# Rebalancing the weight-delta accumulations between the last layer-0 group and the first layer-1 tile, with GpSimd start-up work reordered

A Trainium2 kernel in raw Bass, reviewed for correctness before it was run.

## The reference

~~~python
import numpy as np
import jax
import jax.numpy as jnp
def _softmax(x, axis=-1):
    return jax.nn.softmax(x, axis=axis)
def _gelu(x):
    return jax.nn.gelu(x, approximate=True)
def _silu(x):
    return jax.nn.silu(x)
def _sigmoid(x):
    return jax.nn.sigmoid(x)
def _layernorm(x, axis=-1, eps=1e-05):
    m = jnp.mean(x, axis=axis, keepdims=True)
    v = jnp.var(x, axis=axis, keepdims=True)
    return (x - m) / jnp.sqrt(v + eps)
def _scatter_add(tgt, idx, src, axis=0):
    return tgt.at[idx].add(src)
def _segment_sum(src, seg, n):
    return jax.ops.segment_sum(src, seg, n)
kernel_name = 'mk_cond_resid_d4_seqx_r4_c0a7e5'
def setup_inputs(seed: int=0):
    np.random.seed(seed)
    _w = jnp.asarray
    def _rec_inputs():
        import jax
        import jax.numpy as jnp
        _rk = jax.random.key(seed)
        x = -0.000125 + 0.9999 * jax.random.normal(jax.random.fold_in(_rk, 1), (32, 64, 1024), jnp.float32)
        _lenS = 64 - jax.random.randint(jax.random.fold_in(_rk, 7), (32,), 0, max(1, 64 // 4) + 1, jnp.int32)
        _lenS2 = 64 - jax.random.randint(jax.random.fold_in(_rk, 8), (32,), 0, max(1, 64 // 4) + 1, jnp.int32)
        itok_B_0_23 = jax.random.randint(jax.random.fold_in(_rk, 11), (32,), 0, 24, jnp.int32)
        itok_B_0_7 = jax.random.randint(jax.random.fold_in(_rk, 12), (32,), 0, 8, jnp.int32)
        itok_B_0_31 = jax.random.randint(jax.random.fold_in(_rk, 13), (32,), 0, 32, jnp.int32)
        condB_scale = 0.000342416 + 0.0128191 * jax.random.normal(jax.random.fold_in(_rk, 14), (32,), jnp.float32)
        itok_Bx4096x4096_0_255 = jax.random.randint(jax.random.fold_in(_rk, 15), (32, 1024, 1024), 0, 64, jnp.int32)
        condB_wscale = jax.random.uniform(jax.random.fold_in(_rk, 16), (32,), jnp.float32, 0.0, 0.00091742)
        itok_Bx4096_0_255 = jax.random.randint(jax.random.fold_in(_rk, 18), (32, 1024), 0, 64, jnp.int32)
        condB_bscale = jax.random.uniform(jax.random.fold_in(_rk, 19), (32,), jnp.float32, 0.0, 0.000800939)
        return (x, itok_B_0_23, itok_B_0_7, itok_B_0_31, condB_scale, itok_Bx4096x4096_0_255, condB_wscale, itok_Bx4096_0_255, condB_bscale, _lenS)
    x, itok_B_0_23, itok_B_0_7, itok_B_0_31, condB_scale, itok_Bx4096x4096_0_255, condB_wscale, itok_Bx4096_0_255, condB_bscale, _lenS = _rec_inputs()
    def _L0_cond_setup():
        import jax, jax.numpy as jnp
        import numpy as np
        R = 16
        ALPHA = 32
        SCALING = ALPHA / R
        SLOTS = 32
        IN_F = 1024
        OUT_F = 1024
        B, T = (8, 256)
        key = jax.random.key(seed)
        k1, k2, k3, k4, k5, k6 = jax.random.split(key, 6)
        x = jax.random.normal(k1, (B, T, IN_F), dtype=jnp.float32)
        adapter_mapping = jax.random.randint(k2, (B,), 0, SLOTS, dtype=jnp.int32)
        W = jax.random.normal(k3, (OUT_F, IN_F), dtype=jnp.float32) * 0.02
        b = jax.random.normal(k4, (OUT_F,), dtype=jnp.float32) * 0.02
        lora_As = jax.random.normal(k5, (SLOTS, IN_F, R), dtype=jnp.float32) * 0.02
        lora_Bs = jax.random.normal(k6, (SLOTS, R, OUT_F), dtype=jnp.float32) * 0.02
        return {'x': x, 'adapter_mapping': adapter_mapping, 'W': W, 'b': b, 'lora_As': lora_As, 'lora_Bs': lora_Bs}
    _L0_cond_all = _L0_cond_setup()
    _L0_cond_in = {k: v for k, v in _L0_cond_all.items() if k in ('W', 'b', 'lora_As', 'lora_Bs')}
    del _L0_cond_all
    def _L1_cond_setup():
        import jax, jax.numpy as jnp
        import numpy as np
        TOP_K = 2
        LANG_BIAS = 5.0
        SCALING = 32.0 / 16.0
        LANGUAGE_PAD_ID = -1
        key = jax.random.key(seed)
        ks = jax.random.split(key, 6)
        B, T, D, O, E, R = (4, 512, 1024, 1024, 8, 16)
        x = jax.random.normal(ks[0], (B, T, D), dtype=jnp.float32)
        language_ids = jax.random.randint(ks[1], (B,), 0, E).astype(jnp.int64)
        W = jax.random.normal(ks[2], (O, D), dtype=jnp.float32) * (1.0 / np.sqrt(D))
        Wr = jax.random.normal(ks[3], (E, D), dtype=jnp.float32) * (1.0 / np.sqrt(D))
        A = jax.random.normal(ks[4], (E, R, D), dtype=jnp.float32) * (1.0 / np.sqrt(D))
        Bm = jax.random.normal(ks[5], (O, R), dtype=jnp.float32) * 0.0
        Bm = jnp.broadcast_to(Bm, (E, O, R)) + jax.random.normal(ks[5], (E, O, R), dtype=jnp.float32) * 0.02
        return {'x': x, 'language_ids': language_ids, 'W': W, 'Wr': Wr, 'A': A, 'B': Bm}
    _L1_cond_all = _L1_cond_setup()
    _L1_cond_in = {k: v for k, v in _L1_cond_all.items() if k in ('W', 'Wr', 'A', 'B')}
    del _L1_cond_all
    def _L2_cond_setup():
        import jax, jax.numpy as jnp
        import numpy as np
        S, C, D = (32, 64, 64)
        B, T = (64, 1024)
        key = jax.random.key(seed)
        k_x, k_w, k_s = jax.random.split(key, 3)
        x = jax.random.normal(k_x, (B, C, T), dtype=jnp.float32)
        subjects = jax.random.randint(k_s, (B,), 0, S, dtype=jnp.int64)
        std = float(np.sqrt(2.0 / (C + D)))
        weights = jax.random.normal(k_w, (S, C, D), dtype=jnp.float32) * std * (1.0 / np.sqrt(C))
        biases = jnp.zeros((S, 1, D), dtype=jnp.float32)
        return {'x': x, 'subjects': subjects, 'weights': weights, 'biases': biases}
    _L2_cond_all = _L2_cond_setup()
    _L2_cond_in = {k: v for k, v in _L2_cond_all.items() if k in ('weights', 'biases')}
    del _L2_cond_all
    def _L3_cond_setup():
        import jax, jax.numpy as jnp
        import numpy as np
        key = jax.random.key(seed)
        ks = jax.random.split(key, 10)
        N, OUT, IN = (8, 1024, 1024)
        B, S = (8, 512)
        return {'x': jax.random.normal(ks[0], (B, S, IN), dtype=jnp.float32), 'weight': jax.random.normal(ks[1], (OUT, IN), dtype=jnp.float32) * 0.02, 'bias': jax.random.normal(ks[2], (OUT,), dtype=jnp.float32) * 0.02, 'scale': jax.random.normal(ks[3], (N,), dtype=jnp.float32) * 0.01, 'wq': jax.random.randint(ks[4], (N, OUT, IN), 0, 64, dtype=jnp.int32), 'wscale': jax.random.uniform(ks[5], (N,), dtype=jnp.float32) * 0.001, 'wzp': jax.random.randint(ks[6], (N,), 0, 64, dtype=jnp.int32), 'bq': jax.random.randint(ks[7], (N, OUT), 0, 64, dtype=jnp.int32), 'bscale': jax.random.uniform(ks[8], (N,), dtype=jnp.float32) * 0.001, 'bzp': jax.random.randint(ks[9], (N,), 0, 64, dtype=jnp.int32)}
    _L3_cond_all = _L3_cond_setup()
    _L3_cond_in = {k: v for k, v in _L3_cond_all.items() if k in ('weight', 'bias')}
    del _L3_cond_all
    return {'x': x, 'itok_B_0_23': itok_B_0_23, 'itok_B_0_7': itok_B_0_7, 'itok_B_0_31': itok_B_0_31, 'condB_scale': condB_scale, 'itok_Bx4096x4096_0_255': itok_Bx4096x4096_0_255, 'condB_wscale': condB_wscale, 'itok_Bx4096_0_255': itok_Bx4096_0_255, 'condB_bscale': condB_bscale, '_lenS': _lenS, 'L0_cond_W': _L0_cond_in['W'], 'L0_cond_b': _L0_cond_in['b'], 'L0_cond_lora_As': _L0_cond_in['lora_As'], 'L0_cond_lora_Bs': _L0_cond_in['lora_Bs'], 'L1_cond_W': _L1_cond_in['W'], 'L1_cond_Wr': _L1_cond_in['Wr'], 'L1_cond_A': _L1_cond_in['A'], 'L1_cond_B': _L1_cond_in['B'], 'L2_cond_weights': _L2_cond_in['weights'], 'L2_cond_biases': _L2_cond_in['biases'], 'L3_cond_weight': _L3_cond_in['weight'], 'L3_cond_bias': _L3_cond_in['bias']}
def reference(x, itok_B_0_23, itok_B_0_7, itok_B_0_31, condB_scale, itok_Bx4096x4096_0_255, condB_wscale, itok_Bx4096_0_255, condB_bscale, _lenS, L0_cond_W, L0_cond_b, L0_cond_lora_As, L0_cond_lora_Bs, L1_cond_W, L1_cond_Wr, L1_cond_A, L1_cond_B, L2_cond_weights, L2_cond_biases, L3_cond_weight, L3_cond_bias):
    import jax
    import jax.numpy as jnp
    def _L0_cond_ref(x, adapter_mapping, W, b, lora_As, lora_Bs):
        import jax, jax.numpy as jnp
        import numpy as np
        R = 16
        ALPHA = 32
        SCALING = ALPHA / R
        SLOTS = 32
        IN_F = 1024
        OUT_F = 1024
        B, T = (8, 256)
        base_out = jnp.einsum('bti,oi->bto', x, W) + b
        A = lora_As[adapter_mapping]
        Bm = lora_Bs[adapter_mapping]
        lora_h = jnp.einsum('bti,bir->btr', x, A)
        lora_out = jnp.einsum('btr,bro->bto', lora_h, Bm)
        return base_out + lora_out * SCALING
    def _L1_cond_ref(x, language_ids, W, Wr, A, B):
        import jax, jax.numpy as jnp
        import numpy as np
        TOP_K = 2
        LANG_BIAS = 5.0
        SCALING = 32.0 / 16.0
        LANGUAGE_PAD_ID = -1
        base = jnp.einsum('btd,od->bto', x, W)
        E = Wr.shape[0]
        logits = jnp.einsum('btd,ed->bte', x.astype(jnp.float32), Wr.astype(jnp.float32))
        expert_targets = language_ids
        valid = expert_targets >= 0
        tgt = jnp.where(valid, expert_targets, 0)
        bias = jax.nn.one_hot(tgt, E, dtype=logits.dtype) * LANG_BIAS
        bias = jnp.where(valid[:, None], bias, 0.0)
        logits = logits + bias[:, None, :]
        topw, topi = jax.lax.top_k(logits, TOP_K)
        weights = jax.nn.softmax(topw, axis=-1)
        gates = jnp.sum(jax.nn.one_hot(topi, E, dtype=weights.dtype) * weights[..., None], axis=-2)
        gates = gates.astype(x.dtype)
        h = jnp.einsum('btd,erd->bter', x, A)
        lora_out = jnp.einsum('bter,bte,eor->bto', h, gates, B)
        return base + SCALING * lora_out
    def _L2_cond_ref(x, subjects, weights, biases):
        import jax, jax.numpy as jnp
        import numpy as np
        S, C, D = (32, 64, 64)
        B, T = (64, 1024)
        w = weights[subjects]
        b = biases[subjects]
        out = jnp.einsum('bct,bcd->bdt', x, w)
        return out + jnp.transpose(b, (0, 2, 1))
    def _L3_cond_ref(x, weight, bias, scale, wq, wscale, wzp, bq, bscale, bzp):
        import jax, jax.numpy as jnp
        import numpy as np
        f32 = jnp.float32
        dW = jnp.einsum('i,ijk->jk', scale * wscale, wq.astype(f32)) + jnp.dot(scale, wzp.astype(f32))
        W = weight + dW
        db = jnp.einsum('i,ij->j', scale * bscale, bq.astype(f32)) + jnp.dot(scale, bzp.astype(f32))
        b = bias + db
        return jnp.einsum('bsi,oi->bso', x, W) + b
    x = x + _L0_cond_ref(x, itok_B_0_23, L0_cond_W, L0_cond_b, L0_cond_lora_As, L0_cond_lora_Bs)
    x = x + _L1_cond_ref(x, itok_B_0_7, L1_cond_W, L1_cond_Wr, L1_cond_A, L1_cond_B)
    x = x + _L2_cond_ref(x, itok_B_0_31, L2_cond_weights, L2_cond_biases)
    x = x + _L3_cond_ref(x, L3_cond_weight, L3_cond_bias, condB_scale, itok_Bx4096x4096_0_255, condB_wscale, _lenS, itok_Bx4096_0_255, condB_bscale, _lenS)
    return x
_drawn_inputs = setup_inputs
def setup_inputs(seed=0):
    import zlib
    import numpy as np
    out = dict(_drawn_inputs(seed))
    spreads = {'L2_cond_biases': (0.0, 0.1)}
    factors = {'condB_wscale': 64.0,
     'condB_bscale': 64.0,
     'L0_cond_b': 8.0,
     'L1_cond_Wr': 7.153,
     'L3_cond_weight': 8.0,
     'L3_cond_bias': 64.0}
    for name, (base, spread) in spreads.items():
        noise = np.random.default_rng([zlib.crc32(name.encode()), seed]).standard_normal(out[name].shape)
        drawn = base * np.exp(spread * noise) if base else spread * noise
        out[name] = jnp.asarray(drawn.astype(out[name].dtype))
    for name, factor in factors.items():
        out[name] = (out[name] * factor).astype(out[name].dtype)
    return out
~~~

## The kernel before

This version passed the check below.

Parts that the change does not touch are left out, as marked.

~~~python
from contextlib import ExitStack
import concourse.bass as bass
from concourse import mybir
F32 = mybir.dt.float32
F32R = mybir.dt.float32r
I32 = mybir.dt.int32
U32 = mybir.dt.uint32
ALU = mybir.AluOpType
ACT = mybir.ActivationFunctionType
AX_X = mybir.AxisListType.X
ds = bass.ds
P = 128
BATCH, SEQ, D = 32, 64, 1024
T = BATCH * SEQ
KT = D // P
TT = T // P
GT = 256
NG = T // GT
GB = GT // SEQ
R = 16
NE = 8
ER = NE * R
AW = ER + NE
NB = 512
NQ = 32
HB = 4
HALF = HB * P
RING = 4
UP_Q = NQ * HB
# ... lines 30 to 35 left out
LANG_BIAS = 5.0
SCALING = 2.0
assert L0_Q + L1_UP * 2 * L1_QT == UP_Q and L0_Q + TT * (L1_QT + L3_QT) == 2 * UP_Q
def program(nc, x, scale, wscale, bscale, len_s, slot_id, lang_id, subj_id, wq, bq,
            W0, b0, lora_A, lora_B, W1, Wr, A1, B1, w2, bias2, W3, b3, y):
    w3_upper = nc.dram_tensor("w3_upper", (HALF, D), F32, kind="Internal").ap()
# ... lines 42 to 45 left out
    with ExitStack() as ctx:
        def sb(name, shape, dt=F32, where=ctx):
            return where.enter_context(nc.sbuf_tensor(name, shape, dt))
        def sem(name):
            return ctx.enter_context(nc.semaphore(name))
# ... lines 51 to 72 left out
        ps = ctx.enter_context(nc.psum_tensor("ps", [P, 8, NB], F32))
# ... lines 74 to 104 left out
        class Prep:
# ... lines 106 to 121 left out
            def transpose(self, i, pair):
                rows = self.rows[:, i % self.slots, :]
                for k in range(KT):
                    src = rows[:, k::KT] if self.strided else rows[:, k * P:(k + 1) * P]
                    last = nc.tensor.transpose(banks(2 * pair)[:, k * P:(k + 1) * P], src, ident[:])
                last.then_inc(self.tp, 1)
# ... lines 128 to 139 left out
        def split_x1_hi(it, d):
            if not (isinstance(it, int) and it == 0 and d == 0):
                nc.scalar.wait_ge(base_mm, it * 2 + d)
            nc.scalar.activation(x1_hi[:, d, :, :], act[:, :, ds(it * 2 * P + d * P, P)], ACT.Copy)\
              .then_inc(x1_hi_d, 1)
        def split_x1_lo(eng, it, d):
            eng.wait_ge(x1_hi_d, it * 2 + (d + 1))
            eng.tensor_tensor(x1_lo[:, d, :, :], act[:, :, ds(it * 2 * P + d * P, P)],
                              x1_hi[:, d, :, :].bitcast(F32), ALU.subtract).then_inc(x1_lo_d, 1)
        CUTS = (0, 388, 776, AW + D)
        PIECES = [(CUTS[i], CUTS[i + 1], max(CUTS[i], AW)) for i in range(3)]
# ... lines 151 to 164 left out
        GS = 11
# ... lines 166 to 190 left out
            nc.vector.tensor_tensor(g_w[:, 1:2], g_w[:, 0:1], e_gap[:], ALU.mult).then_inc(gs, 1)
            step(8)
            for i in range(2):
                last = nc.vector.tensor_scalar(g_one[:, i, :], iota8[:], top_f[:, i:i + 1], g_w[:, i:i + 1],
                                               ALU.is_equal, ALU.mult)
            last.then_inc(gs, 1)
            step(9)
            nc.vector.tensor_tensor(gate[:, :, 0], g_one[:, 0, :], g_one[:, 1, :], ALU.add).then_inc(gs, 1)
            step(10)
            nc.vector.tensor_tensor(hg.rearrange("p (e r) -> p e r", e=NE),
                                    ps[:, 3 * d, 0:ER].rearrange("p (e r) -> p e r", e=NE),
                                    gate[:].to_broadcast([P, NE, R]), ALU.mult).then_inc(gs, 1)
        def l1_piece(d, i, ks=range(KT)):
            c0, c1, f = PIECES[i]
            xh, xl = x1_hi[:, d, :, :], x1_lo[:, d, :, :]
            for k in ks:
                for n, (a, b) in enumerate(((xh, w_hi), (xl, w_hi), (xh, w_lo))):
                    last = nc.tensor.matmul(ps[:, 3 * d + i, 0:c1 - c0], a[:, k, :], b[:, k, c0:c1],
                                            start=(k == 0 and n == 0),
                                            stop=(i == 0 and k == KT - 1 and n == 2))
            return last
        with ExitStack() as ph:
            A_raw = sb("A_raw", [P, GB, KT * R], F32, ph)
            xT_hi = x_hi[:].rearrange("p (k t) -> p k t", k=KT)
            xT_lo = x_lo[:].rearrange("p (k t) -> p k t", k=KT)
            A_hi = w_hi[:, :, 0:P]
            A_lo = w_lo[:, :, 0:P]
            B_st = sb("B_st", [P, D], F32R, ph)
            h_hi = sb("h_hi", [P, GT], F32R, ph)
            h_lo = sb("h_lo", [P, GT], F32R, ph)
            consts = h_own[:].rearrange("p b s -> p (b s)")
            scale_bc, wscale_bc, len_bc, len_f, lang_bc = (consts[:, n * NQ:(n + 1) * NQ] for n in range(5))
            len_bc, lang_bc = len_bc.bitcast(I32), lang_bc.bitcast(I32)
            lang_tt = sb("lang_tt", [P, TT, 1], F32, ph)
            same = sb("same", [P, 2 * GB], F32, ph)
            PAIRS = KT // 2
            HBANK = 6
            Y = [(4, 5, 7)[o % 3] for o in range(KT)]
            x_ld = [sem(f"x_ld{d}") for d in range(2)]
            A_ld, B_ld = sem("A_ld"), sem("B_ld")
            consts_ld, rows_ld = sem("consts_ld"), sem("rows_ld")
            len_d = sem("len_d")
            cst = sem("cst")
            dve_s = sem("dve_s")
            A_hi_d, A_lo_d, B_hi_d, B_lo_d = sem("A_hi_d"), sem("A_lo_d"), sem("B_hi_d"), sem("B_lo_d")
            xtp = sem("xtp")
            xhi_d, xlo_d = sem("xhi_d"), sem("xlo_d")
            x_used = sem("x_used")
            h_mm, h_own_d, h_hi_d, h_lo_d = sem("h_mm"), sem("h_own_d"), sem("h_hi_d"), sem("h_lo_d")
            w3_s0 = sem("w3_s0")
            y_mm = sem("y_mm")
            prep0 = Prep("w0", stage, RING, strided=True)
            PAIR0 = (2, 0, 1, 0, 1, 0, 1, 0)
            prep1 = Prep("w1", rows_in, 2)
            SEQ1 = ("A", 0, 1, 2, 3, 4, 5, 6, "R", 7, "B")
            PAIR1 = (0, 1, 0, 1, 0, 1, 0, 1, 3, 2, 3)
            ITEM_R, ITEM_B = SEQ1.index("R"), SEQ1.index("B")
            B1_raw = B_raw[:].rearrange("p (e j r) -> p e j r", e=NE, j=KT)
            b_by_j = rows_in[:, ITEM_B % 2, :].rearrange("p (j e r) -> p j e r", j=KT, e=NE)
            b1_ld, b_perm = sem("b1_ld"), sem("b_perm")
            LG = NG - 1
            ADDS1 = (3, 1, 2, 2, 2, 2, 2, 1, 1, 0)
            assert sum(ADDS1) == L0_QG + RING
            block = ph.enter_context(nc.Block())
            @block.sync
            def _(sp):
                def load_x(g):
                    for d in range(2):
                        sp.dma_start(rows_in[:, d, :], x_rows[ds(g * GT + d * P, P), :]).then_inc(x_ld[d], 16)
                def load_adapters(g):
                    for b in range(GB):
                        s = sp.value_load(slot_row[0:1, ds(g * GB + b, 1)], min_val=0, max_val=lora_A.shape[0] - 1)
                        sp.dma_start(A_raw[:, b, :], lora_A_v[ds(s, 1), :, :].rearrange("a p n -> p (a n)"))\
                          .then_inc(A_ld, 16)
                        for copy in range(2):
                            r0 = copy * GB * R + b * R
                            sp.dma_start(B_raw[r0:r0 + R, :], lora_B[ds(s, 1), :, :].rearrange("a r n -> (a r) n"))\
                              .then_inc(B_ld, 16)
                def load_w0(n):
                    if n >= RING:
                        sp.wait_ge(prep0.tp, n - RING + 1)
                    prep0.load(sp, n, W0[n * P:(n + 1) * P, :])
                load_x(0)
                for n in range(4):
                    load_w0(n)
                sp.wait_ge(rows_ld, 48)
                load_adapters(0)
                load_w0(4)
                load_w0(5)
                sp.dma_start(w3_sum[:], W3[0:HALF, :].rearrange("(b p) n -> p b n", p=P)).then_inc(w3_ld, 16)
                load_w0(6)
                load_w0(7)
                sp.wait_ge(xtp, PAIRS)
                load_x(1)
                sp.wait_ge(A_lo_d, 1)
                sp.wait_ge(B_lo_d, 1)
                load_adapters(1)
                for b in range(RING):
                    sp.wait_ge(prep0.tp, KT - RING + b + 1)
                    load_q(sp, b, 0, 0)
                stream_q(sp, 0, L0_QG, L0_N0, range(RING, 10), 0)
                sp.wait_ge(xtp, 2 * PAIRS)
                load_x(2)
                stream_q(sp, 0, L0_QG, L0_N0, range(10, L0_QG), 0)
                with sp.Fori(1, LG - 1) as g:
                    stream_q(sp, g, L0_QG, L0_N0, range(5), 0)
                    sp.wait_ge(A_lo_d, g + 1)
                    sp.wait_ge(B_lo_d, g + 1)
                    load_adapters(g + 1)
                    stream_q(sp, g, L0_QG, L0_N0, range(5, 10), 0)
                    sp.wait_ge(xtp, g * PAIRS + 2 * PAIRS)
                    load_x(g + 2)
                    stream_q(sp, g, L0_QG, L0_N0, range(10, L0_QG), 0)
                stream_q(sp, LG - 1, L0_QG, L0_N0, range(5), 0)
                sp.wait_ge(A_lo_d, LG)
                sp.wait_ge(B_lo_d, LG)
                load_adapters(LG)
                stream_q(sp, LG - 1, L0_QG, L0_N0, range(5, 10), 0)
                sp.wait_ge(xtp, NG * PAIRS)
                free_q = 0
                for i, what in enumerate(SEQ1):
                    if i >= 2:
                        sp.wait_ge(prep1.tp, i - 1)
# ... lines 314 to 319 left out
                    if i == 1:
                        stream_q(sp, LG - 1, L0_QG, L0_N0, range(10, L0_QG), 0)
                    if i >= 1:
                        more_q = min(ADDS1[i - 1], L0_QG + RING - free_q)
                        stream_q(sp, LG, L0_QG, L0_N0, range(free_q, free_q + more_q), 0)
                        free_q += more_q
                    if i == 1:
# ... lines 327 to 330 left out
            def _(pool):
# ... lines 332 to 376 left out
                for i, what in enumerate(SEQ1):
                    if isinstance(what, int):
                        prep1.add_identity(pool, i, what)
            @block.scalar
            def _(act_e):
# ... lines 382 to 398 left out
                def split_x(g):
                    for j in range(PAIRS):
                        act_e.wait_ge(xtp, g * PAIRS + (j + 1))
                        if not (isinstance(g, int) and g == 0):
                            act_e.wait_ge(x_used, (g - 1) * PAIRS + (j + 1))
                        nc.scalar.activation(xT_hi[:, 2 * j:2 * j + 2, :].rearrange("p k t -> p (k t)"),
# ... lines 405 to 439 left out
                end_of_group(0)
                with act_e.Fori(1, LG) as g:
                    split_h(g)
                    for o in range(5):
                        out(g, o)
                    end_of_group(g)
                def w1_high(i):
# ... lines 447 to 451 left out
                    elif i == ITEM_B:
                        act_e.wait_ge(prep1.tp, i + 1)
                        nc.scalar.activation(b1_hi[:].rearrange("q (p j) -> q j p", j=KT), tiles(2 * PAIR1[i]),
                                             ACT.Copy, scale=SCALING).then_inc(prep1.hi, 1)
                    else:
                        prep1.high(i, PAIR1[i], 0 if i == 0 else AW + SEQ1[i] * P)
                split_h(LG)
                w1_high(0)
                w1_high(1)
                out(LG, 0)
                out(LG, 1)
                for o in range(2, KT):
                    w1_high(o)
                    out(LG, o)
                act_e.wait_ge(y_out, 2 + KT)
                split_x1_hi(0, 0)
# ... lines 468 to 472 left out
            def _(pe):
# ... lines 474 to 483 left out
                def adapters(g):
                    pe.wait_ge(A_lo_d, g + 1)
                    for k in range(KT):
                        if k % 2 == 0:
                            pe.wait_ge(xlo_d, g * PAIRS + (k // 2 + 1))
                        for n, (a, b) in enumerate(((A_hi, xT_hi), (A_lo, xT_hi), (A_hi, xT_lo))):
                            last = nc.tensor.matmul(ps[:, HBANK, 0:GT], a[:, k, :], b[:, k, :],
                                                    start=(k == 0 and n == 0), stop=(k == KT - 1 and n == 2))
                    last.then_inc(h_mm, 1)
                def base(g, o):
                    pe.wait_ge(y_out, g * KT + (o + 1 if o < 2 else o))
                    cols = slice(AW + o * P, AW + (o + 1) * P)
                    for k in range(KT):
                        for n, (a, b) in enumerate(((w_hi, xT_hi), (w_lo, xT_hi), (w_hi, xT_lo))):
                            last = nc.tensor.matmul(ps[:, Y[o], 0:GT], a[:, k, cols], b[:, k, :],
                                                    start=(k == 0 and n == 0), stop=False)
                        if o == KT - 1 and k % 2:
                            last.then_inc(x_used, 1)
                def lora(o):
# ... lines 503 to 529 left out
                for o in range(2, KT):
# ... lines 531 to 535 left out
                    if o == 5:
                        pe.wait_ge(prep0.lo, KT)
                        transpose_x(1)
                with pe.Fori(1, LG) as g:
                    adapters(g)
                    base(g, 0)
# ... lines 542 to 550 left out
                def w1_transpose(i):
# ... lines 552 to 555 left out
                    elif pair >= 2:
                        pe.wait_ge(y_out, LG * KT + 2 + (6 if pair == 3 else KT))
                    if what == "R":
                        prep1.arrived(pe, i)
# ... lines 560 to 566 left out
                    elif what == "B":
                        pe.wait_ge(b_perm, 1)
                    else:
                        pe.wait_ge(prep1.ident, what + 1)
                    prep1.transpose(i, pair)
                adapters(LG)
                base(LG, 0)
                w1_transpose(0)
                base(LG, 1)
                w1_transpose(1)
                wait_h(LG)
                lora(0)
                lora(1)
                for o in range(2, KT):
                    w1_transpose(o)
                    base(LG, o)
                    lora(o)
                w1_transpose(ITEM_R)
# ... lines 585 to 591 left out
            def _(dve):
# ... lines 593 to 605 left out
                    nc.vector.tensor_tensor(h_lo[:], h_own[:].rearrange("p b s -> p (b s)"), h_hi[:].bitcast(F32),
                                            ALU.subtract).then_inc(h_lo_d, 1)
                def add(g, a, b):
                    add_q(g, L0_QG, L0_N0, range(a, b), 0)
                def w0_low(n):
                    prep0.low(n, PAIR0[n], AW + n * P)
                split_x(0)
                for n in range(3):
                    w0_low(n)
                dve.wait_ge(consts_ld, 64)
                nc.vector.tensor_tensor(coef[:], scale_bc, wscale_bc, ALU.mult).then_inc(dve_s, 1)
                half = P // 2
                nc.vector.tensor_copy(lang_tt[0:half, :, 0], lang_bc[0:half, 0::2]).then_inc(dve_s, 1)
                nc.vector.tensor_copy(lang_tt[half:P, :, 0], lang_bc[half:P, 1::2]).then_inc(dve_s, 1)
                dve.wait_ge(len_d, 1)
                nc.vector.tensor_tensor(len_f, len_f, scale_bc, ALU.mult).then_inc(dve_s, 1)
                dve.wait_ge(dve_s, 4)
                nc.vector.reduce_sum(s0[:], len_f, AX_X).then_inc(dve_s, 1)
                w0_low(3)
                dve.wait_ge(cst, 7)
                dve.wait_ge(dve_s, 5)
                own_h(0)
                nc.vector.tensor_tensor(lang_bias[:], lang_tt[:].to_broadcast([P, TT, NE]),
                                        iota8[:].rearrange("p (a e) -> p a e", a=1).to_broadcast([P, TT, NE]),
                                        ALU.is_equal).then_inc(dve_s, 1)
                low_h(0)
                dve.wait_ge(dve_s, 6)
                nc.vector.tensor_scalar(lang_bias[:], lang_bias[:], LANG_BIAS, None, ALU.mult).then_inc(dve_s, 1)
                w0_low(4)
                w0_low(5)
                dve.wait_ge(w3_ld, 16)
                for b in range(HB):
                    nc.vector.tensor_scalar(w3_sum[:, b, :], w3_sum[:, b, :], s0[:, 0:1], None, ALU.add)\
                      .then_inc(w3_s0, 1)
                w0_low(6)
                dve.wait_ge(w3_s0, HB)
                add(0, RING, RING + 1)
                w0_low(7)
                add(0, RING + 1, 10)
                split_x(1)
                add(0, 10, L0_QG)
                with dve.Fori(1, LG) as g:
                    add(g, 0, 2)
                    own_h(g)
                    add(g, 2, 3)
                    low_h(g)
                    add(g, 3, 10)
                    split_x(g + 1)
                    add(g, 10, L0_QG)
                def w1_low(i):
                    if i == ITEM_R:
                        prep1.low(i, PAIR1[i], ER, NE)
                    elif i == ITEM_B:
                        dve.wait_ge(prep1.hi, i + 1)
                        perm = "q (p j) -> q j p"
                        nc.vector.scalar_tensor_tensor(
                            out=b1_lo[:].rearrange(perm, j=KT), in0=tiles(2 * PAIR1[i]), scalar=SCALING,
                            in1=b1_hi[:].bitcast(F32).rearrange(perm, j=KT),
                            op0=ALU.mult, op1=ALU.subtract).then_inc(prep1.lo, 1)
                    else:
                        prep1.low(i, PAIR1[i], 0 if i == 0 else AW + SEQ1[i] * P)
                add(LG, 0, 2)
                own_h(LG)
                add(LG, 2, ADDS1[0])
                low_h(LG)
                added = ADDS1[0]
                for i in range(KT):
                    w1_low(i)
                    add(LG, added, added + ADDS1[i + 1])
                    added += ADDS1[i + 1]
                split_x1_lo(dve, 0, 0)
                for i in (ITEM_R, ITEM_R + 1):
                    w1_low(i)
                gating(0, 0, lambda j: None)
                w1_low(ITEM_B)
        with ExitStack() as l1:
            w2_bd = sb("w2_bd", [P, 2, P], F32, l1)
            bias_bc = sb("bias_bc", [P, 2, 1, P], F32, l1)
            hg_hi = sb("hg_hi", [P, P], F32R, l1)
            hg_lo = sb("hg_lo", [P, P], F32R, l1)
            OUT2 = 6
            hgt, y1_mm, l2_mm = (sem(n) for n in ("hgt", "y1_mm", "l2_mm"))
            hg_hi_d, hg_lo_d = sem("hg_hi_d"), sem("hg_lo_d")
            prep3 = Prep("w3", stage, RING)
            w2_zero, w2_ld = sem("w2_zero"), [sem(f"w2_ld{d}") for d in range(2)]
            w2_d = sem("w2_d")
            block = l1.enter_context(nc.Block())
            @block.sync
            def _(sp):
                per, n0 = 2 * L1_QT, L0_Q
                last = TT // 2 - 1
                with sp.Fori(0, L1_UP - 1) as it:
                    stream_q(sp, it, per, n0, range(per), 0)
                stream_q(sp, L1_UP - 1, per, n0, range(per - RING), 0)
                for b in range(HB):
                    sp.wait_ge(sum_done, UP_Q + b + 1)
                    sp.dma_start(w3_upper[b * P:(b + 1) * P, :], w3_sum[:, b, :]).then_inc(up_st[b], 16)
                    stream_q(sp, L1_UP - 1, per, n0, [per - RING + b], 1)
                with sp.Fori(L1_UP, last) as it:
                    stream_q(sp, it, per, n0, range(per), 1)
                stream_q(sp, last, per, n0, range(per - RING), 1)
                for b in range(HB):
                    sp.wait_ge(up_st[b], 16)
                    sp.wait_ge(sum_done, L0_Q + TT * L1_QT + b + 1)
                    prep3.load(sp, b, w3_upper[b * P:(b + 1) * P, :])
            @block.gpsimd
            def _(pool):
                def load(it, d):
                    for c in range(2):
                        s = pool.value_load(subj_row[0:1, ds(it * 4 + (2 * d + c), 1)], min_val=0,
                                            max_val=w2.shape[0] - 1)
                        part = slice(c * SEQ, (c + 1) * SEQ)
                        pool.dma_start(w2_bd[part, d, part], w2[ds(s, 1), :, :].rearrange("a c n -> (a c) n"))\
                            .then_inc(w2_ld[d], 16)
                        pool.dma_start(bias_bc[:, d, 0, part],
                                       bias2[ds(s, 1), :, :].rearrange("a b n -> (a b) n").to_broadcast([P, SEQ]))\
                            .then_inc(w2_ld[d], 16)
                def tile(it, d):
                    pool.wait_ge(w2_ld[d], it * 64 + 64)
                    nc.gpsimd.tensor_tensor(w2_bd[:, d, :], w2_bd[:, d, :], ident[:], ALU.add).then_inc(w2_d, 1)
                def reload(it, d):
                    pool.wait_ge(x3_out, it * 2 + d)
                    load(it, d)
                nc.gpsimd.memset(w2_bd[:], 0.0).then_inc(w2_zero, 1)
                pool.wait_ge(w2_zero, 1)
                load(0, 0)
                load(0, 1)
                split_x1_lo(pool, 0, 1)
                tile(0, 0)
                tile(0, 1)
                split_x1_lo(pool, 1, 0)
                last = TT // 2 - 1
                with pool.Fori(1, last) as it:
                    reload(it, 0)
                    split_x1_lo(pool, it, 1)
                    tile(it, 0)
                    reload(it, 1)
                    split_x1_lo(pool, it + 1, 0)
                    tile(it, 1)
                reload(last, 0)
                split_x1_lo(pool, last, 1)
                tile(last, 0)
                reload(last, 1)
                tile(last, 1)
            @block.scalar
            def _(act_e):
                def tile(it, d, nxt):
                    n1 = d + 1
                    if nxt:
                        split_x1_hi(*nxt)
                    if not (isinstance(it, int) and it == 0 and d == 0):
                        exp_gap(it, d)
                    act_e.wait_ge(hgt, it * 2 + n1)
                    nc.scalar.activation(hg_hi[:], ps[:, OUT2, 0:P], ACT.Copy).then_inc(hg_hi_d, 1)
                    act_e.wait_ge(y1_mm, it * 2 + n1)
                    for i, (c0, c1, f) in enumerate(PIECES):
                        piece = nc.scalar.activation(x2[:, f - AW:c1 - AW], ps[:, 3 * d + i, f - c0:c1 - c0], ACT.Copy)
                    piece.then_inc(x2_d, 1)
                tile(0, 0, (0, 1))
                tile(0, 1, (1, 0))
                with act_e.Fori(1, TT // 2 - 1) as it:
                    tile(it, 0, (it, 1))
                    tile(it, 1, (it + 1, 0))
                tile(TT // 2 - 1, 0, (TT // 2 - 1, 1))
                tile(TT // 2 - 1, 1, None)
            @block.tensor
            def _(pe):
                def l2(it, d):
                    n1 = d + 1
                    pe.wait_ge(x2_d, it * 2 + (n1 + 2))
                    pe.wait_ge(w2_d, it * 2 + n1)
                    pe.wait_ge(x3_out, it * 2 + n1)
                    for k in range(KT):
                        cols = slice(k * P, (k + 1) * P)
                        last = nc.tensor.matmul(banks(OUT2)[:, cols], x2[:, cols], w2_bd[:, d, :],
                                                start=True, stop=True)
                    last.then_inc(l2_mm, 1)
                def tile(it, d, prev):
                    n1 = d + 1
                    first_tile = isinstance(it, int) and it == 0 and d == 0
                    if not first_tile:
                        pe.wait_ge(x1_lo_d, it * 2 + n1)
                        pe.wait_ge(x2_d, it * 2 + n1)
                        l1_piece(d, 0).then_inc(h1_mm, 1)
                        l1_piece(d, 1)
                    if prev:
                        l2(*prev)
                    l1_piece(d, 2, range(6))
                    pe.wait_ge(gs, it * (2 * GS) + (d + 1) * GS)
                    pe.wait_ge(x3_out, it * 2 + n1)
                    nc.tensor.transpose(ps[:, OUT2, 0:P], hg, ident[:]).then_inc(hgt, 1)
                    last = l1_piece(d, 2, range(6, KT))
                    last.then_inc(base_mm, 1)
                    pe.wait_ge(hg_lo_d, it * 2 + n1)
                    for i, (c0, c1, f) in enumerate(PIECES):
                        for n, (a, b) in enumerate(((hg_hi, b1_hi), (hg_lo, b1_hi), (hg_hi, b1_lo))):
                            last = nc.tensor.matmul(ps[:, 3 * d + i, f - c0:c1 - c0], a[:], b[:, f - AW:c1 - AW],
                                                    start=False, stop=(n == 2), skip_group_check=(i == 0))
                    last.then_inc(y1_mm, 1)
                tile(0, 0, None)
                tile(0, 1, (0, 0))
                with pe.Fori(1, TT // 2) as it:
                    tile(it, 0, (it - 1, 1))
                    tile(it, 1, (it, 0))
                l2(TT // 2 - 1, 1)
            @block.vector
            def _(dve):
                def out_x3(it, d):
                    dve.wait_ge(l2_mm, it * 2 + (d + 1))
                    nc.vector.tensor_tensor(act[:, :, ds(it * 2 * P + d * P, P)], tiles(OUT2),
                                            bias_bc[:, d, :, :].to_broadcast([P, KT, P]), ALU.add).then_inc(x3_out, 1)
                def tile(it, d, prev, half):
                    def add(a, b):
                        if isinstance(it, int) and it == L1_UP:
                            begin = [j for j in range(d * L1_QT + a, d * L1_QT + b) if j < HB]
                            for j in begin:
                                dve.wait_ge(ring_ld[j], 16 * (UP_Q // RING + 1))
                                dve.wait_ge(up_st[j], 16)
                                nc.vector.tensor_scalar(w3_sum[:, j, :], ring[:, j, :], coef[:, 0:1], None, ALU.mult)\
                                  .then_inc(sum_done, 1)
                            a += len(begin)
                        add_q(it, 2 * L1_QT, L0_Q, range(d * L1_QT + a, d * L1_QT + b), half)
                    if isinstance(it, int) and it == 0 and d == 0:
                        add(0, 5)
                    else:
                        add(0, 3)
                        gating(it, d, lambda j: add(3 + j, 4 + j))
                    if prev:
                        out_x3(*prev)
                    add(5, 6)
                    dve.wait_ge(hg_hi_d, it * 2 + (d + 1))
                    nc.vector.tensor_tensor(hg_lo[:], ps[:, OUT2, 0:P], hg_hi[:].bitcast(F32), ALU.subtract)\
                      .then_inc(hg_lo_d, 1)
                    add(6, 8)
                def pair(it, half):
                    tile(it, 0, (it - 1, 1), half)
                    tile(it, 1, (it, 0), half)
                tile(0, 0, None, 0)
                tile(0, 1, (0, 0), 0)
                with dve.Fori(1, L1_UP) as it:
                    pair(it, 0)
                pair(L1_UP, 1)
                with dve.Fori(L1_UP + 1, TT // 2) as it:
                    pair(it, 1)
                out_x3(TT // 2 - 1, 1)
        with ExitStack() as l3:
            b3_bc = B_raw
            x3_hi, x3_lo = x1_hi, x1_lo
            y_sb = sb("y_sb", [P, 2, NB], F32, l3)
            low_rows = rows_in
            bq_i = low_rows[0:NQ, 0, :].bitcast(I32)
            bq_f = y_sb[0:NQ, :, :].rearrange("p a n -> p (a n)")
            sc_col = sb("sc_col", [NQ, 2], F32, l3)
            cb = sb("cb", [NQ, 1], F32, l3)
            cb_bc = sb("cb_bc", [NQ, P], F32, l3)
            ones = sb("ones", [NQ, P], F32, l3)
            b3_ld, b3_s, b3_mm, bq_cv, b3_out = (sem(n) for n in ("b3_ld", "b3_s", "b3_mm", "bq_cv", "b3_out"))
            x3_hi_d, x3_lo_d, y3_mm = sem("x3_hi_d"), sem("x3_lo_d"), sem("y3_mm")
            y3_st = [sem(f"y3_st{d}") for d in range(2)]
            low_ld, low_w = sem("low_ld"), sem("low_w")
            low_id, low_tp, low_hi, low_lo = (sem(n) for n in ("low_id", "low_tp", "low_hi", "low_lo"))
            PER, N0 = 2 * L3_QT, L0_Q + TT * L1_QT
            ITS = TT // 2
            LOW_BANKS = (2, 4, 6, 2)
            block = l3.enter_context(nc.Block())
            @block.sync
            def _(sp):
                def store(it, d, half):
                    sp.wait_ge(y3_out, it * 2 + (half * TT + d + 3))
                    sp.dma_start(y_rows[ds(it * 2 * P + d * P, P), half * NB:(half + 1) * NB], y_sb[:, d, :])\
                      .then_inc(y3_st[d], 16)
                sp.dma_start(sc_col[:, 0:1], scale.rearrange("(n a) -> n a", a=1)).then_inc(b3_ld, 16)
                sp.dma_start(sc_col[:, 1:2], bscale.rearrange("(n a) -> n a", a=1)).then_inc(b3_ld, 16)
                sp.dma_start(bq_i, bq).then_inc(b3_ld, 16)
                sp.dma_start(b3_bc[:], row(b3).to_broadcast([P, D])).then_inc(b3_ld, 16)
                for b in range(HB):
                    sp.wait_ge(prep3.tp, b + 1)
                    load_q(sp, b, (N0 - UP_Q) // RING, 1)
                sp.wait_ge(bq_cv, 1)
                for pair in range(2):
                    if pair:
                        sp.wait_ge(low_w, 2)
                    r0 = HALF + pair * 2 * P
                    sp.dma_start(low_rows[:], W3[r0:r0 + 2 * P, :].rearrange("(b p) n -> p b n", p=P))\
                      .then_inc(low_ld, 16)
                with sp.Fori(0, ITS - 1) as it:
                    for d in range(2):
                        stream_q(sp, it, PER, N0, range(d * L3_QT, (d + 1) * L3_QT), 1)
                        store(it, d, 0)
                for d in range(2):
                    store(ITS - 1, d, 0)
                with sp.Fori(0, ITS) as it:
                    for d in range(2):
                        store(it, d, 1)
                for d in range(2):
# ... lines 901 to 910 left out
            def _(act_e):
                def split(it, d, half):
                    if not (isinstance(it, int) and it == 0 and half == 0):
                        act_e.wait_ge(y3_mm, it * 2 + (half * TT + d - 1))
                    nc.scalar.activation(x3_hi[:, d, :, :], act[:, :, ds(it * 2 * P + d * P, P)], ACT.Copy)\
# ... lines 916 to 936 left out
            def _(pe):
                def half_of_l3(half):
                    with pe.Fori(0, ITS) as it:
                        for d in range(2):
# ... lines 941 to 944 left out
                            for k in range(KT):
                                for n, (a, b) in enumerate(((xh, w_hi), (xl, w_hi), (xh, w_lo))):
                                    last = nc.tensor.matmul(ps[:, d, :], a[:, k, :], b[:, k, cols],
                                                            start=(k == 0 and n == 0), stop=(k == KT - 1 and n == 2))
                            last.then_inc(y3_mm, 1)
                for b in range(HB):
# ... lines 951 to 971 left out
            def _(dve):
# ... lines 973 to 976 left out
                def out(it, d, half):
                    dve.wait_ge(y3_mm, it * 2 + (half * TT + d + 1))
                    if not (isinstance(it, int) and it == 0 and half == 0):
                        dve.wait_ge(y3_st[d], it * 16 + 16 * half * ITS)
                    nc.vector.tensor_tensor(y_sb[:, d, :], ps[:, d, :], b3_bc[:, half * NB:(half + 1) * NB],
# ... lines 982 to 1006 left out
                LAST = ITS - 1
# ... lines 1008 to 1029 left out
_INS = ["x", "condB_scale", "condB_wscale", "condB_bscale", "_lenS", "itok_B_0_23", "itok_B_0_7",
# ... lines 1031 to 1033 left out
def kernel(**inputs):
# ... lines 1035 to 1039 left out
    for name in _INS:
        a = np.ascontiguousarray(inputs[name])
        arrays[f"in_{name}"] = a
        args.append(nc.dram_tensor(f"in_{name}", a.shape, mybir.dt.from_np(a.dtype), kind="ExternalInput").ap())
    args.append(nc.dram_tensor("out", (BATCH, SEQ, D), F32, kind="ExternalOutput").ap())
# ... lines 1045 to 1047 left out
~~~

## The change

The change shortens the path into layer 1. In the last layer-0 group the Vector engine does fewer quantised-weight accumulations before `own_h`, `low_h` and the first W1 splits, and more of them later, through a new `ADDS1` schedule with the same total. In the first layer-1 tile only two accumulations come before `hg_lo`, and the other six follow it. GpSimd produces the second `x1_lo` tile before it queues the second set of layer-2 weight loads.

~~~diff
--- before.py
+++ after.py
@@ -248,9 +248,9 @@
             B1_raw = B_raw[:].rearrange("p (e j r) -> p e j r", e=NE, j=KT)
             b_by_j = rows_in[:, ITEM_B % 2, :].rearrange("p (j e r) -> p j e r", j=KT, e=NE)
             b1_ld, b_perm = sem("b1_ld"), sem("b_perm")
             LG = NG - 1
-            ADDS1 = (3, 1, 2, 2, 2, 2, 2, 1, 1, 0)
+            ADDS1 = (1, 1, 1, 2, 2, 2, 2, 2, 2, 1)
             assert sum(ADDS1) == L0_QG + RING
             block = ph.enter_context(nc.Block())
             @block.sync
             def _(sp):
@@ -663,11 +663,10 @@
                             in1=b1_hi[:].bitcast(F32).rearrange(perm, j=KT),
                             op0=ALU.mult, op1=ALU.subtract).then_inc(prep1.lo, 1)
                     else:
                         prep1.low(i, PAIR1[i], 0 if i == 0 else AW + SEQ1[i] * P)
-                add(LG, 0, 2)
+                add(LG, 0, ADDS1[0])
                 own_h(LG)
-                add(LG, 2, ADDS1[0])
                 low_h(LG)
                 added = ADDS1[0]
                 for i in range(KT):
                     w1_low(i)
@@ -728,10 +727,10 @@
                     load(it, d)
                 nc.gpsimd.memset(w2_bd[:], 0.0).then_inc(w2_zero, 1)
                 pool.wait_ge(w2_zero, 1)
                 load(0, 0)
+                split_x1_lo(pool, 0, 1)
                 load(0, 1)
-                split_x1_lo(pool, 0, 1)
                 tile(0, 0)
                 tile(0, 1)
                 split_x1_lo(pool, 1, 0)
                 last = TT // 2 - 1
@@ -824,20 +823,22 @@
                                 nc.vector.tensor_scalar(w3_sum[:, j, :], ring[:, j, :], coef[:, 0:1], None, ALU.mult)\
                                   .then_inc(sum_done, 1)
                             a += len(begin)
                         add_q(it, 2 * L1_QT, L0_Q, range(d * L1_QT + a, d * L1_QT + b), half)
-                    if isinstance(it, int) and it == 0 and d == 0:
-                        add(0, 5)
+                    first = isinstance(it, int) and it == 0 and d == 0
+                    if first:
+                        add(0, 2)
                     else:
                         add(0, 3)
                         gating(it, d, lambda j: add(3 + j, 4 + j))
                     if prev:
                         out_x3(*prev)
-                    add(5, 6)
+                    if not first:
+                        add(5, 6)
                     dve.wait_ge(hg_hi_d, it * 2 + (d + 1))
                     nc.vector.tensor_tensor(hg_lo[:], ps[:, OUT2, 0:P], hg_hi[:].bitcast(F32), ALU.subtract)\
                       .then_inc(hg_lo_d, 1)
-                    add(6, 8)
+                    add(2 if first else 6, 8)
                 def pair(it, half):
                     tile(it, 0, (it - 1, 1), half)
                     tile(it, 1, (it, 0), half)
                 tile(0, 0, None, 0)
~~~

## The check

The check is the build for the chip, then a run in the instruction-level simulator with its race detector on. The run must end, and the outputs must be finite and agree with the reference within bounds. The ways it can end:

A. it passes
B. a data race: two accesses to the same memory (SBUF, PSUM or DRAM) that nothing orders, a PSUM bank conflict among them
C. a semaphore race: a wait that different increments can meet, or an increment or clear that is not ordered with a wait and can change what the wait sees
D. deadlock or hang: instructions wait on each other for ever, whether the build finds the cycle, the simulator stops, or the run times out
E. NaN or inf turns up in an output or on the way
F. wrong values: finite, but they differ from the reference by more than the check allows
G. a read of memory that was never written or still holds another tile's data, or an access out of bounds
H. the build refuses the kernel: no space, an operand or instruction that the hardware rules do not allow, or a check of the builder such as low-precision accumulation
I. the chip stops the program with an error

## The review, before the run

**Constants.** `UP_Q` = 32·4 = 128, `TT` = 16, `NG` = 8, `LG` = 7, `KT` = 8 and `RING` = 4. The old `ADDS1` sums to 16, so the assert gives `L0_QG` = 12. With `L1_QT` = 8 this fits `L0_Q` = 96. The new tuple also sums to 16, so the assert passes.

**GpSimd reorder.** `split_x1_lo(pool, 0, 1)` waits for `x1_hi_d` ≥ 2, hence for ScalarE's `split_x1_hi(0, 1)`, which waits for `base_mm` ≥ 1. PE's `tile(0, 0, None)` raises `base_mm` without needing `w2_d` or `w2_ld`. No cycle arises from delaying `load(0, 1)`. Its readers still wait on `w2_ld[1]` and `w2_d`. Safe.

**First layer-1 tile on DVE.** `add(0, 2)` then `add(2, 8)` gives 8 adds, as before. Other tiles still do 3, five inside `gating` or after it, and 2 more. SP's `stream_q` follows the same order, and `hg_lo` still waits on `hg_hi_d`. Safe.

**`own_h(LG)` and `low_h(LG)`.** Only the number of adds around them changes. Their own waits are untouched. Safe.

**`ADDS1`, the place that deserves the least trust.** Two engines consume this tuple and must agree on the sum of the entries that each reads.

- SP runs `for i, what in enumerate(SEQ1)`. `SEQ1` has 11 items, and for i ≥ 1 it takes `ADDS1[i - 1]`, so i = 1..10 uses entries 0..9. It streams 1+1+1+2+2+2+2+2+2+1 = 16 indices, j = 0..15 of group `LG`.
- DVE does `add(LG, 0, ADDS1[0])`, then `for i in range(KT)` with `ADDS1[i + 1]`, so entries 1..8. Entry 9 is never read. After the loop come `split_x1_lo`, two `w1_low` calls, `gating(0, 0, lambda j: None)` and `w1_low(ITEM_B)`, none of which adds.

The old entry 9 was 0, so the DVE total was 16. The new entry 9 is 1, so the DVE total is 15. The add for j = 15 (chunk 95) is never issued.

**What SP waits for.** The helper body is not shown, but its use fixes its meaning. Four chunks are preloaded with `load_q`. Each `stream_q` index j then waits for add j to free its ring slot and loads the chunk four later. The last four upper-half indices in layer 1 load with half = 1, which confirms this. The explicit waits, such as `sp.wait_ge(sum_done, UP_Q + b + 1)` for the add at 124 + b, show `sum_done` carrying a starting credit of 4.

At i = 10, `free_q` is 15 and `more_q` = min(1, 1) = 1. SP must wait for add 95, that is `sum_done` = 100. DVE stops at 95 adds, or 99.

**Can a later add release it?** The next adds are in the layer-1 block. That block reuses the memory freed by `ph`, and GpSimd starts with an unguarded `memset(w2_bd[:])`, so the block boundary must join the engines. DVE cannot pass it while SP is stuck.

Without such a join the first layer-1 add would release SP, but the counter would stay one short. Then `sp.wait_ge(sum_done, L0_Q + TT * L1_QT + b + 1)` at b = 3 needs 228 and sees at most 227. It hangs either way.

**Earlier SP waits.** At i = 9 SP needs 15 adds, which DVE finishes after `w1_low(7)`, item 7 having been loaded at i = 7. Items before 10 make progress. The stall is at the last ring refill of layer 0.

**Other modes.** No new shape, dtype, bank or start flag appears. Ring slots are still guarded by `ring_ld` and `sum_done`. A missing chunk would also give wrong values, but the run does not get that far.

Chances: A 3%, B 2%, C 1%, D 90%, E 0.5%, F 2%, G 0.5%, H 0.5%, I 0.5%.

Forecast: D

## The result

The version deadlocked.

~~~text
DeadlockException: Deadlock detected!
simulate(): machine quiescent with 5 timeline(s) still parked — deadlock:
  core 0 I-2316: parked on SemWait { wait: SyncWait { sync_type: semaphore, id: 97, ant_name: Some("barrier_Pool_Activation_PE_DVE_SP_release"), wait_mode: sem_ge_imm, wait_value: Some(1), wait_reg: None }, receive_overhead_ns: 4 }
  core 0 I-2318: parked on SemWait { wait: SyncWait { sync_type: semaphore, id: 97, ant_name: Some("barrier_Pool_Activation_PE_DVE_SP_release"), wait_mode: sem_ge_imm, wait_value: Some(1), wait_reg: None }, receive_overhead_ns: 12 }
  core 0 I-2320: parked on SemWait { wait: SyncWait { sync_type: semaphore, id: 97, ant_name: Some("barrier_Pool_Activation_PE_DVE_SP_release"), wait_mode: sem_ge_imm, wait_value: Some(1), wait_reg: None }, receive_overhead_ns: 11 }
  core 0 I-2324: parked on SemWait { wait: SyncWait { sync_type: semaphore, id: 96, ant_name: Some("barrier_Pool_Activation_PE_DVE_SP_gather"), wait_mode: sem_ge_imm, wait_value: Some(4), wait_reg: None }, receive_overhead_ns: 8 }
  core 0 I-595: parked on SemWait { wait: SyncWait { sync_type: semaphore, id: 104, ant_name: Some("sum_done"), wait_mode: sem_ge_imm, wait_value: Some(100), wait_reg: None }, receive_overhead_ns: 0 }
  Core 0: DVE waits for PL, PL waits for SP, SP waits for DVE.
  The program has branches, so an instruction said to be still to come may never run.
  Core 0: DVE is stuck at I-2320 (EventSemaphore, just before kernel.py:102): barrier_Pool_Activation_PE_DVE_SP_release (Sem97) is 0 and must be >= 1. PL I-2325 (EventSemaphore, just before kernel.py:728) would add 4, but comes 1 instruction after I-2324, where PL is stuck; 2 more instructions would add to it.
  Core 0: PL is stuck at I-2324 (EventSemaphore, just before kernel.py:728): barrier_Pool_Activation_PE_DVE_SP_gather (Sem96) is 3 and must be >= 4. SP I-2321 (Drain, just after kernel.py:90) would add 1, but comes 2 instructions after I-595, where SP is stuck; 8 more instructions would add to it.
  Core 0: SP is stuck at I-595 (DMACopy, kernel.py:90): sum_done (Sem104) is 99 and must be >= 100. DVE I-3390 (TensorScalarPtr, kernel.py:102) would add 1, but comes 3 instructions after I-2320, where DVE is stuck; 79 more instructions would add to it.
  Core 0: PE is stuck at I-2318 (EventSemaphore, just before kernel.py:208): barrier_Pool_Activation_PE_DVE_SP_release (Sem97) is 0 and must be >= 1. PL I-2325 (EventSemaphore, just before kernel.py:728) would add 4, but comes 1 instruction after I-2324, where PL is stuck; 2 more instructions would add to it.
  ... the rest is left out
~~~

## The repair

A later version passed the same check. Against the failing version:

~~~diff
--- before.py
+++ after.py
@@ -243,19 +243,19 @@
             PAIR0 = (2, 0, 1, 0, 1, 0, 1, 0)
             prep1 = Prep("w1", rows_in, 2)
             SEQ1 = ("A", 0, 1, 2, 3, 4, 5, 6, "R", 7, "B")
             PAIR1 = (0, 1, 0, 1, 0, 1, 0, 1, 3, 2, 3)
             ITEM_R, ITEM_B = SEQ1.index("R"), SEQ1.index("B")
             B1_raw = B_raw[:].rearrange("p (e j r) -> p e j r", e=NE, j=KT)
             b_by_j = rows_in[:, ITEM_B % 2, :].rearrange("p (j e r) -> p j e r", j=KT, e=NE)
             b1_ld, b_perm = sem("b1_ld"), sem("b_perm")
             LG = NG - 1
-            ADDS1 = (1, 1, 1, 2, 2, 2, 2, 2, 2, 1)
+            ADDS1 = (1, 1, 1, 2, 2, 2, 2, 2, 3, 0)
             assert sum(ADDS1) == L0_QG + RING
             block = ph.enter_context(nc.Block())
             @block.sync
             def _(sp):
                 def load_x(g):
                     for d in range(2):
                         sp.dma_start(rows_in[:, d, :], x_rows[ds(g * GT + d * P, P), :]).then_inc(x_ld[d], 16)
                 def load_adapters(g):
                     for b in range(GB):
~~~

## Why

**The fault.** `ADDS1` is read by two engines that stop at different entries. The new tuple puts a nonzero count in the one entry that only SP reads.

SP walks `for i, what in enumerate(SEQ1)`, eleven items. For i = 1 to 10 it takes `ADDS1[i - 1]`, so entries 0 to 9. The Vector engine issues `add(LG, 0, ADDS1[0])` and then, in `for i in range(KT)`, `add(LG, added, added + ADDS1[i + 1])`. That covers entries 0 to 8. Nothing in its layer-0 block reads entry 9.

With `(3, 1, 2, 2, 2, 2, 2, 1, 1, 0)` the last entry was 0 and both sides reached 16. With `(1, 1, 1, 2, 2, 2, 2, 2, 2, 1)` SP streams 16 indices and the Vector engine adds 15. `assert sum(ADDS1) == L0_QG + RING` sums all ten entries, so it passes.

**The numbers.** `L0_QG` is 12. Group 0 does adds 4 to 11, which is 8. Groups 1 to 6 do 12 each, which is 72. The last group now does 15. The total is 95, where 96 were due. The printed `sum_done` of 99 equals 95 plus a starting credit of 4. At i = 10, SP has `free_q` = 15 and streams index 15, whose wait is 96 + 4 = 100. This matches "sum_done (Sem104) is 99 and must be >= 100".

**The order.** On SP, the refill I-595 comes first and the Drain I-2321, which would count SP into the barrier, comes two instructions later. On the Vector engine, the barrier wait I-2320 comes first and the next increment of `sum_done`, I-3390, comes three instructions later. On GpSimd, the gather wait I-2324 comes just before the instruction that would release the others.

The add for index 15 is issued nowhere, so SP waits for an increment of `sum_done`, and the next one that the Vector engine has lies beyond the barrier. The Vector engine waits for GpSimd's release, and GpSimd, with 3 of 4 arrivals, waits for SP. PE is parked on the same release as a consequence.

**The repair.** It changes only `ADDS1`, to `(1, 1, 1, 2, 2, 2, 2, 2, 3, 0)`. Entries 0 to 8 now sum to 16, so the Vector engine's last loop trip does adds 13 to 15. Entry 9 is 0, so SP streams nothing at i = 10. At i = 9 SP waits for those three adds, which the Vector engine issues before the block ends. This cures the fault: the missing add is restored and no wait is removed.

**Not involved.** The repair leaves every other edit in place: the merged `add(LG, 0, ADDS1[0])`, the GpSimd move of `split_x1_lo(pool, 0, 1)`, and the `first` branch in the layer-1 tile. The later version passed with them.

**Not settled.** The bodies of `stream_q` and `add_q` are left out, so the starting credit is inferred from the counts. Reading entry 9 on the Vector engine before its block ends would also balance the counts; not run. The repaired kernel still has two loops that read different lengths of one tuple, and its assert still does not check that.

## On a chip

A chip would very likely hang in the same way, because the next increment of `sum_done` lies behind a barrier that is part of the built program. This rests on the code and the tool's semaphore values; the Trainium skill's "Debugging Trainium Hangs" page names an unsatisfiable set of semaphore waits as a usual cause of a kernel hang. It was not run on a chip.

## The review in hindsight

The forecast was right, and the deciding step was counting how far each engine reads the tuple: "Entry 9 is never read" on the Vector engine, against SP's "i = 1..10 uses entries 0..9". From that the review predicted the exact values, "`sum_done` = 100" against 99, and the refill at i = 10 as the stall.

It could not see what the block boundary emits. It inferred a join from the reused memory and the unguarded `memset(w2_bd[:])`, then also worked out what would follow without one. The run shows the barrier, so the first branch is the real one.

One real flaw lies in a part it called safe. "Other tiles still do 3, five inside `gating` or after it, and 2 more" sums to ten. The printed ranges give 3 before `gating`, one and two after it, and leave indices 3 and 4 to `gating`, whose full body is not printed, which makes eight. The slip did not touch the conclusion.

## What to carry to other kernels

When a schedule table drives two engines, list which entries each loop reads and compare the sums over those entries, not over the whole table. A zero in an entry that only one side reads can hide a mismatch until the table is rebalanced, and an assert on the total will not notice. Work removed from one block is not made up by the next block when a barrier stands between them and another engine must pass its wait first.
